# A change to a kernel

A Trainium2 kernel in raw Bass. Each change is traced through the code before it is run; then its result is given, and at the end why.

## The inputs

The reference program's inputs, by name, type and shape:

~~~text
x: float32 [32, 64, 512]
ctx_4096: float32 [32, 64, 512]
g_xattn: float32 [1]
g_ffn: float32 [1]
L0_xattn_Wq: float32 [4096, 512]
L0_xattn_Wk: float32 [1024, 512]
L0_xattn_Wv: float32 [1024, 512]
L0_xattn_Wd: float32 [512, 4096]
L0_ffn_qweight: int32 [512, 384]
L0_ffn_weight_scale: float32 [512, 1]
L0_ffn_weight_zero_point: float32 [512, 1]
L0_ffn_bias: float32 [512]
~~~

## The kernel

This version passes the check below. Parts that the changes do not touch are left out, as marked.

~~~python
from contextlib import ExitStack
import concourse.bass as bass
from concourse import mybir
F32 = mybir.dt.float32
F16 = mybir.dt.float16
I32 = mybir.dt.int32
ALU = mybir.AluOpType
ACT = mybir.ActivationFunctionType
AX = mybir.AxisListType
P = 128
B, S, D = 32, 64, 512
HEADS, GROUPS, DK = 32, 8, 128
HPG = HEADS // GROUPS
KC = D // P
TOKENS = B * S
BT = 512
BLOCKS = TOKENS // BT
TILES = BT // P
BPB = BT // S
PAIRS = HPG // 2
HI, LO = 0, 1
PASSES = ((HI, HI), (HI, LO), (LO, HI))
UNITS = 10
LN_EPS = 1e-5
XN_SCALE = 2.0 ** 8
W_SCALE = 2.0 ** 12
Q_SCALE = 2.0 ** -15
K_SCALE = 2.0 ** -20
P_SCALE = 2.0 ** 10
AV_SCALE = 2.0 ** -10
SCORE_UNSCALE = 1.0 / (XN_SCALE * W_SCALE * Q_SCALE * W_SCALE * W_SCALE * K_SCALE) * DK ** -0.5
Y_UNSCALE = 1.0 / (W_SCALE * W_SCALE * K_SCALE * W_SCALE)
MASKED = -3.0e38
EXPONENT = 0x7F800000
RSQRT_MAGIC = 0x5F3759DF
def build(nc, x, ctxT, wqT, wkT, wvT, wdT, g_x, g_f, qw, w_scale, w_zero, bias, out):
    with ExitStack() as stack:
        def sb(name, shape, dt=F32):
            return stack.enter_context(nc.sbuf_tensor(name, shape, dt))
        def bank(name):
            return stack.enter_context(nc.psum_tensor(name, [P, BT], F32))
        def sem(name):
            return stack.enter_context(nc.semaphore(name))
# ... lines 44 to 67 left out
        ZERO_ROW, SCALE_ROW, BIAS_ROW = range(3)
# ... lines 69 to 98 left out
        rs = sb("rs", [P, 5, TILES])
        rs_t = sb("rs_t", [P, 2, TILES])
        rstd = sb("rstd", [P, TILES])
        x_sum = sb("x_sum", [P, TILES])
        pa = [bank("pa0"), bank("pa1")]
        py = [bank("py0"), bank("py1")]
        av = [bank("av0"), bank("av1")]
# ... lines 106 to 110 left out
        wqkv_ld = sem("wqkv_ld")
# ... lines 112 to 121 left out
        w_red_ok = sem("w_red_ok")
# ... lines 123 to 131 left out
        wv_hi, wv_lo = sem("wv_hi"), sem("wv_lo")
# ... lines 133 to 140 left out
        x_hi, x_lo = sem("x_hi"), sem("x_lo")
        xT_mm = sem("xT_mm")
        xT_ok = sem("xT_ok")
        q_mm, q_hi, q_lo = sem("q_mm"), sem("q_hi"), sem("q_lo")
        k_mm, k_hi, k_lo = sem("k_mm"), sem("k_hi"), sem("k_lo")
        v_mm, v_hi, v_lo = sem("v_mm"), sem("v_hi"), sem("v_lo")
# ... lines 147 to 161 left out
        f_zero, f_scaled, xb_ok, f_out = sem("f_zero"), sem("f_scaled"), sem("xb_ok"), sem("f_out")
        def wait(eng, s, count):
            if not isinstance(count, int) or count > 0:
                eng.wait_ge(s, count)
        def groups(eng, step):
            for tb in range(BLOCKS):
                step(0, tb, True, False)
            with eng.Fori(1, GROUPS - 1) as g:
                for tb in range(BLOCKS):
                    step(g, tb, False, False)
            for tb in range(BLOCKS):
                step(GROUPS - 1, tb, False, True)
        def following(g, tb):
            return (g, tb + 1, 4 * g + tb + 1) if tb + 1 < BLOCKS else (g + 1, 0, 4 * g + BLOCKS)
        def toks(tb):
            return slice(tb * BT, (tb + 1) * BT)
        block = stack.enter_context(nc.Block())
        @block.sync
        def _(sp):
            def load_x(tb):
                sp.dma_start(xacc[:, tb * TILES:(tb + 1) * TILES, :],
                             x[tb * TILES:(tb + 1) * TILES].rearrange("t p d -> p t d")).then_inc(x_ld[tb], 16)
            def load_ctx(tb):
                wait(sp, c_hi, tb - 1)
                wait(sp, c_lo, tb - 1)
                sp.dma_start(c_raw[:, tb % 2, :], ctxT[tb]).then_inc(c_ld[tb], 16)
            def load_qkv(g):
                sp.dma_start(raw_k[:, :, :], wkT[g].rearrange("p (k n) -> p k n", k=KC)).then_inc(wqkv_ld, 16)
                sp.dma_start(raw_q[:, :, :, :], wqT[g].rearrange("p (h k n) -> p h k n", h=HPG, k=KC)).then_inc(wqkv_ld, 16)
                sp.dma_start(raw_v[:, :, :], wvT[g].rearrange("p (k n) -> p k n", k=KC)).then_inc(wqkv_ld, 16)
            def load_d(g):
                sp.dma_start(raw_d[:, :, :], wdT[g].rearrange("p (h n) -> p h n", h=HPG)).then_inc(wd_ld, 16)
            def duplicate_v(m, par):
                sp.wait_ge(v_hi, m + 1)
# ... lines 196 to 198 left out
                        sp.dma_start(v_dup[half * S:(half + 1) * S, par, src::2, :, :],
                                     v_nat[src * S:(src + 1) * S, :, :, :]).then_inc(v_dup_ld[par], 16)
            load_x(0)
            load_ctx(0)
            load_qkv(0)
            sp.dma_start(gates[:, 0:1], g_x.partition_broadcast(P)).then_inc(g_ld, 16)
            sp.dma_start(gates[:, 1:2], g_f.partition_broadcast(P)).then_inc(g_ld, 16)
            load_d(0)
            load_x(1)
            load_ctx(1)
            load_x(2)
# ... lines 210 to 212 left out
            def step(g, tb, first, last):
# ... lines 214 to 216 left out
                if not last and tb == 0:
# ... lines 218 to 220 left out
                    sp.wait_ge(wk_lo, g + 1)
                    sp.wait_ge(wv_hi, g + 1)
                    sp.wait_ge(wv_lo, g + 1)
                    load_qkv(g + 1)
                    sp.wait_ge(wd_hi, 4 * (g + 1))
# ... lines 226 to 231 left out
                    sp.dma_start(ff_rows[:, ZERO_ROW, :], w_zero.partition_broadcast(P)).then_inc(ff_ld, 16)
                    sp.dma_start(ff_rows[:, SCALE_ROW, :], w_scale.partition_broadcast(P)).then_inc(ff_ld, 16)
                    sp.dma_start(ff_rows[:, BIAS_ROW, :], bias.partition_broadcast(P)).then_inc(ff_ld, 16)
                if last and tb > 0:
                    store(tb - 1)
                if not (last and tb == BLOCKS - 1):
                    duplicate_v(m, tbm % 2)
            def store(tb):
                for t in range(tb * TILES, (tb + 1) * TILES):
                    sp.wait_ge(f_out, t + 1)
                    sp.dma_start(out[t], xacc[:, t, :]).then_inc(stored, 16)
            groups(sp, step)
            store(BLOCKS - 1)
            sp.wait_ge(stored, 16 * BLOCKS * TILES)
        @block.gpsimd
        def _(pool):
            pool.memset(ident[:, :], 0.0).then_inc(const_0, 1)
            pool.memset(mask[:, :, :], 0.0).then_inc(const_0, 1)
            pool.wait_ge(const_0, 2)
            pool.affine_select(out=ident[:, :], in_=ident[:, :], compare_op=ALU.not_equal, fill=1.0, base=0,
                               pattern=[[-1, P]], channel_multiplier=1).then_inc(const_ok, 1)
            for half in range(2):
                pool.wait_ge(const_ok, half + 1)
                rows = mask[half * S:(half + 1) * S, 0, :]
                pool.affine_select(out=rows, in_=rows, compare_op=ALU.is_ge, fill=MASKED, base=0,
                                   pattern=[[-1, S]], channel_multiplier=1).then_inc(const_ok, 1)
            def reduce_ctx(tb):
                pool.wait_ge(c_max_ok, tb + 1)
                pool.partition_all_reduce(c_all[:, tb:tb + 1], c_max[:, tb:tb + 1], P,
                                          bass.bass_isa.ReduceOp.max).then_inc(c_red_ok, 1)
            def reduce_w(g):
                pool.wait_ge(w_max_ok, 4 * (g + 1))
                pool.sem_inc(w_max_seen, 1)
                pool.partition_all_reduce(w_all[:, :], w_max[:, :], P,
                                          bass.bass_isa.ReduceOp.max).then_inc(w_red_ok, 1)
            pool.wait_ge(const_ok, 3)
            reduce_ctx(0)
            pool.wait_ge(c_red_ok, 1)
            reduce_w(0)
            pool.wait_ge(w_red_ok, 1)
            reduce_ctx(1)
            def step(g, tb, first, last):
                if first and tb < 2:
                    reduce_ctx(tb + 2)
                if not last and tb == 1:
                    reduce_w(g + 1)
                if last and tb > 0:
                    residual(tb - 1)
            def residual(tb):
                for t in range(tb * TILES, (tb + 1) * TILES):
                    if t == 0:
                        pool.wait_ge(row_ok, 3)
                    pool.wait_ge(xn_ok, BLOCKS * TILES + t + 1)
                    pool.tensor_tensor(xacc[:, t, :], xacc[:, t, :], ff_rows[:, BIAS_ROW, :],
                                       ALU.add).then_inc(xb_ok, 1)
# ... lines 287 to 289 left out
        def _(act):
            def split_ctx(tb):
                act.wait_ge(c_ld[tb], 16)
                act.wait_ge(c_mul_ok, tb + 1)
                act.activation(cT[:, HI, :, toks(tb)], c_raw[:, tb % 2, :].rearrange("p (k n) -> p k n", k=KC),
                               ACT.Copy, scale=c_mul[:, tb:tb + 1]).then_inc(c_hi, 1)
            def split_wq(g, h):
                if h == 0:
                    act.wait_ge(w_mul_ok, g + 1)
                act.activation(wq[:, HI, h, :, :], raw_q[:, h, :, :], ACT.Copy,
                               scale=w_mul[:, 0:1]).then_inc(wq_hi, 1)
            def split_wk(g):
                act.wait_ge(w_mul_ok, g + 1)
                act.activation(wk[:, HI, :, :], raw_k[:, :, :], ACT.Copy, scale=w_mul[:, 1:2]).then_inc(wk_hi, 1)
            def split_wv(g):
                act.activation(wv[:, HI, :, :], raw_v[:, :, :], ACT.Copy, scale=w_mul[:, 2:3]).then_inc(wv_hi, 1)
            def split_wd(g):
                wait(act, y_mm, 16 * g)
                for h in range(HPG):
                    act.activation(wd[:, HI, h, :], raw_d[:, h, :], ACT.Copy, scale=w_mul[:, 3:4]).then_inc(wd_hi, 1)
            def q_part(m, h):
                act.wait_ge(q_mm, 4 * m + h + 1)
                act.activation(q[:, HI, :, h, :], pa[h % 2][:, :].rearrange("p (b s) -> p b s", b=BPB), ACT.Copy,
                               scale=Q_SCALE).then_inc(q_hi, 1)
            def k_part(m):
                act.wait_ge(k_mm, m + 1)
                act.activation(k[:, HI, :], pa[0][:, :], ACT.Copy, scale=K_SCALE).then_inc(k_hi, 1)
            def v_part(m, par):
                act.wait_ge(v_mm, m + 1)
                wait(act, v_dup_ld[1 - par], 32 * (m + par))
                act.activation(v_nat[:, :, HI, :], pa[1][:, :].rearrange("p (t n) -> p t n", t=TILES), ACT.Copy,
                               scale=K_SCALE).then_inc(v_hi, 1)
            def ln_hi(t, summed):
                act.wait_ge(xn_ok, t + 1)
                wait(act, xT_mm, t - 1)
                act.activation(xh[:, t % 2, HI, :], xn[:, t % 2, :], ACT.Copy,
                               accum_out=x_sum[:, t % TILES:t % TILES + 1] if summed else None).then_inc(x_hi, 1)
            def ln_out(t):
                act.wait_ge(xT_mm, t + 1)
                at = t % (BLOCKS * TILES) * P
                act.copy(xT[:, :, :, at:at + P],
                         av[t % 2][:, :].bitcast(F16).rearrange("p (c k n) -> p c k n", c=2, k=KC)).then_inc(xT_ok, 1)
            def exp(n, p):
                act.wait_ge(shifted, 2 * n + p + 1)
                act.activation(sc[:, p, :, :], sc[:, p, :, :], ACT.Exp).then_inc(exp_ok, 1)
            def p_part(n, p):
                act.wait_ge(norm_ok, 2 * n + p + 1)
                act.copy(pr[:, p, :, HI, :], sc[:, p, :, :]).then_inc(p_hi, 1)
            def p_transposed(n, p):
                act.wait_ge(pT_mm, 2 * n + p + 1)
                act.copy(pT[:, :, 2 * p:2 * p + 2, :],
                         pp[:, :].bitcast(F16).rearrange("p (b e s) -> p b e s", b=BPB, e=2)).then_inc(pT_ok, 1)
            def av_part(n, j):
                act.wait_ge(av_mm, 4 * n + j + 1)
                for bb in range(2):
                    at = (2 * j + bb) * S
                    last = act.activation(att[:, HI, :, at:at + S],
                                          av[j % 2][:, bb * 256:(bb + 1) * 256].rearrange("p (h s) -> p h s", h=HPG),
                                          ACT.Copy, scale=AV_SCALE)
                last.then_inc(av_hi, 1)
            def block_tiles(tb, base, summed):
                t0 = base + tb * TILES
                ln_hi(t0, summed)
                for t in range(t0 + 1, t0 + TILES):
                    ln_hi(t, summed)
                    ln_out(t - 1)
                ln_out(t0 + TILES - 1)
            act.wait_ge(g_ld, 32)
            act.activation(tg[:, :], gates[:, :], ACT.Tanh).then_inc(tanh_ok, 1)
            block_tiles(0, 0, False)
            for h in range(HPG):
                split_wq(0, h)
            split_wk(0)
            split_wv(0)
            split_ctx(0)
            for h in range(HPG):
                q_part(0, h)
            k_part(0)
            v_part(0, 0)
            split_ctx(1)
            block_tiles(1, 0, False)
            def step(g, tb, first, last):
                n = 4 * g + tb
                gm, tbm, m = following(g, tb)
                ahead = not (last and tb == BLOCKS - 1)
                if tb == 0:
                    if not first:
                        act.wait_ge(wd_ld, 16 * (g + 1))
                    split_wd(g)
                if ahead:
                    q_part(m, 0)
                    if tb == 2 and not last:
                        split_wq(g + 1, 0)
                exp(n, 0)
                if ahead:
                    q_part(m, 1)
                    if tb == 2 and not last:
                        split_wq(g + 1, 1)
                p_part(n, 0)
                exp(n, 1)
                if ahead:
                    q_part(m, 2)
                    if tb == 2 and not last:
                        split_wq(g + 1, 2)
                if last and tb > 0:
                    block_tiles(tb - 1, BLOCKS * TILES, True)
                p_part(n, 1)
                p_transposed(n, 0)
                if ahead:
                    q_part(m, 3)
                    if tb == 2 and not last:
                        split_wq(g + 1, 3)
                p_transposed(n, 1)
                if ahead:
                    k_part(m)
                    if tb == 2 and not last:
                        split_wk(g + 1)
                av_part(n, 0)
                av_part(n, 1)
                if ahead:
                    v_part(m, tbm % 2)
                    if tb == 2 and not last:
                        split_wv(g + 1)
                av_part(n, 2)
                av_part(n, 3)
                if first and tb < 2:
                    split_ctx(tb + 2)
                    block_tiles(tb + 2, 0, False)
            groups(act, step)
            block_tiles(BLOCKS - 1, BLOCKS * TILES, True)
        @block.vector
        def _(dve):
            def power_of_two(raw, guarded, pow2, inverse, factor, cols, red_ok, grd_ok, pow_ok, inv_ok_, mul_ok, count):
                dve.wait_ge(red_ok, count)
                dve.tensor_scalar(guarded[:, cols], raw[:, cols], 1e-30, None, ALU.max).then_inc(grd_ok, 1)
                dve.wait_ge(grd_ok, count)
                dve.tensor_scalar(pow2[:, cols].bitcast(I32), guarded[:, cols].bitcast(I32), EXPONENT, None,
# ... lines 427 to 429 left out
                dve.wait_ge(inv_ok_, count)
                dve.tensor_scalar(factor[:, cols], inverse[:, cols], W_SCALE, None, ALU.mult).then_inc(mul_ok, 1)
            def ctx_max(tb):
                dve.wait_ge(c_ld[tb], 16)
                dve.tensor_reduce(c_max[:, tb:tb + 1], c_raw[:, tb % 2, :], AX.X, ALU.max,
                                  apply_absolute_value=True).then_inc(c_max_ok, 1)
            def ctx_lo(tb):
                power_of_two(c_all, c_grd, c_pow, c_inv, c_mul, slice(tb, tb + 1),
                             c_red_ok, c_grd_ok, c_pow_ok, c_inv_ok, c_mul_ok, tb + 1)
# ... lines 439 to 443 left out
                                                    scalar=c_mul[:, tb:tb + 1], in1=cT[:, HI, kc, toks(tb)],
                                                    op0=ALU.mult, op1=ALU.subtract)
                last.then_inc(c_lo, 1)
            def weight_max(g):
                dve.wait_ge(wqkv_ld, 48 * (g + 1))
                for i, raw in enumerate((raw_q[:, :, :, :].rearrange("p h k n -> p (h k n)"),
                                         raw_k[:, :, :].rearrange("p k n -> p (k n)"),
                                         raw_v[:, :, :].rearrange("p k n -> p (k n)"),
                                         raw_d[:, :, :].rearrange("p h n -> p (h n)"))):
                    if i == 3:
                        dve.wait_ge(wd_ld, 16 * (g + 1))
                    dve.tensor_reduce(w_max[:, i:i + 1], raw, AX.X, ALU.max,
                                      apply_absolute_value=True).then_inc(w_max_ok, 1)
            def weight_scale(g):
                power_of_two(w_all, w_grd, w_pow, w_inv, w_mul, slice(0, 4),
                             w_red_ok, w_grd_ok, w_pow_ok, w_inv_ok, w_mul_ok, g + 1)
                for i in range(2):
                    dve.tensor_tensor(w_prod[:, i:i + 1], w_pow[:, 2 * i:2 * i + 1], w_pow[:, 2 * i + 1:2 * i + 2],
                                      ALU.mult).then_inc(w_prod_ok, 1)
                dve.wait_ge(w_mul_ok, g + 1)
# ... lines 464 to 477 left out
            def split_wq(g, h):
                dve.wait_ge(wq_hi, 4 * g + h + 1)
                lo_part(wq[:, LO, h, :, :], raw_q[:, h, :, :], w_mul[:, 0:1], wq[:, HI, h, :, :], wq_lo)
            def split_wk(g):
                dve.wait_ge(wk_hi, g + 1)
                lo_part(wk[:, LO, :, :], raw_k[:, :, :], w_mul[:, 1:2], wk[:, HI, :, :], wk_lo)
            def split_wv(g):
                dve.wait_ge(wv_hi, g + 1)
                lo_part(wv[:, LO, :, :], raw_v[:, :, :], w_mul[:, 2:3], wv[:, HI, :, :], wv_lo)
            def split_wd(g):
                for h in range(HPG):
                    dve.wait_ge(wd_hi, 4 * g + h + 1)
                    lo_part(wd[:, LO, h, :], raw_d[:, h, :], w_mul[:, 3:4], wd[:, HI, h, :], wd_lo)
            def q_part(m, h):
                dve.wait_ge(q_hi, 4 * m + h + 1)
                lo_part(q[:, LO, :, h, :], pa[h % 2][:, :].rearrange("p (b s) -> p b s", b=BPB), Q_SCALE,
                        q[:, HI, :, h, :], q_lo)
            def k_part(m):
                dve.wait_ge(k_hi, m + 1)
                lo_part(k[:, LO, :], pa[0][:, :], K_SCALE, k[:, HI, :], k_lo)
            def v_part(m):
                dve.wait_ge(v_hi, m + 1)
                lo_part(v_nat[:, :, LO, :], pa[1][:, :].rearrange("p (t n) -> p t n", t=TILES), K_SCALE,
                        v_nat[:, :, HI, :], v_lo)
# ... lines 502 to 512 left out
            def normalise(n, p):
                dve.wait_ge(exp_ok, 2 * n + p + 1)
                dve.tensor_reduce(row_sum[:, p, :], sc[:, p, :, :], AX.X, ALU.add).then_inc(sum_ok, 1)
                dve.wait_ge(sum_ok, 2 * n + p + 1)
                dve.reciprocal(row_inv[:, p, :], row_sum[:, p, :]).then_inc(inv_ok, 1)
                dve.wait_ge(inv_ok, 2 * n + p + 1)
                dve.scalar_tensor_tensor(out=sc[:, p, :, :], in0=sc[:, p, :, :], scalar=P_SCALE,
                                         in1=row_inv[:, p, :].unsqueeze(2).to_broadcast([P, BPB, S]),
                                         op0=ALU.mult, op1=ALU.mult).then_inc(norm_ok, 1)
            def p_part(n, p):
                dve.wait_ge(p_hi, 2 * n + p + 1)
                dve.tensor_tensor(pr[:, p, :, LO, :], sc[:, p, :, :], pr[:, p, :, HI, :],
                                  ALU.subtract).then_inc(p_lo, 1)
            def av_part(n, j):
                dve.wait_ge(av_hi, 4 * n + j + 1)
                for bb in range(2):
                    at = (2 * j + bb) * S
                    last = dve.scalar_tensor_tensor(
                        out=att[:, LO, :, at:at + S],
                        in0=av[j % 2][:, bb * 256:(bb + 1) * 256].rearrange("p (h s) -> p h s", h=HPG),
                        scalar=AV_SCALE, in1=att[:, HI, :, at:at + S], op0=ALU.mult, op1=ALU.subtract)
                last.then_inc(av_lo, 1)
            def y_part(n, tb, j):
                dve.wait_ge(y_mm, 4 * n + j + 1)
                t = tb * TILES + j
                dve.scalar_tensor_tensor(out=xacc[:, t, :], in0=py[j % 2][:, :], scalar=f_y[:, tb:tb + 1],
                                         in1=xacc[:, t, :], op0=ALU.mult, op1=ALU.add).then_inc(y_ok, 1)
# ... lines 540 to 592 left out
            def ffn_out(t):
                dve.wait_ge(f_mm, t + 1)
                dve.scalar_tensor_tensor(out=xs[:, t % 2, :], in0=ff_rows[:, ZERO_ROW, :],
                                         scalar=x_sum[:, t % TILES:t % TILES + 1],
                                         in1=py[t % 2][:, :], op0=ALU.mult, op1=ALU.add).then_inc(f_zero, 1)
                dve.wait_ge(f_zero, t + 1)
                dve.tensor_tensor(xs[:, t % 2, :], xs[:, t % 2, :], ff_rows[:, SCALE_ROW, :],
                                  ALU.mult).then_inc(f_scaled, 1)
                dve.wait_ge(f_scaled, t + 1)
                dve.wait_ge(xb_ok, t + 1)
                dve.tensor_tensor(xacc[:, t, :], xacc[:, t, :], xs[:, t % 2, :], ALU.add).then_inc(f_out, 1)
            ln_stats(0, False)
            for t in range(TILES):
                ln_tile(t)
            ctx_max(0)
            weight_max(0)
            weight_scale(0)
            for h in range(HPG):
                split_wq(0, h)
# ... lines 612 to 614 left out
            dve.wait_ge(tanh_ok, 1)
            dve.tensor_scalar(tgy[:, :], tg[:, 0:1], Y_UNSCALE, None, ALU.mult).then_inc(tgy_ok, 1)
            dve.wait_ge(tgy_ok, 1)
            ctx_max(1)
            for h in range(HPG):
                q_part(0, h)
            k_part(0)
            v_part(0)
            ctx_lo(1)
            ln_stats(1, False)
            for t in range(TILES, 2 * TILES):
                ln_tile(t)
            def step(g, tb, first, last):
                n = 4 * g + tb
                gm, tbm, m = following(g, tb)
                ahead = not (last and tb == BLOCKS - 1)
                reweigh = tb == 2 and not last
                if first:
                    if tb == 0:
                        dve.wait_ge(const_ok, 3)
                    unscale(g, slice(tb, tb + 1), 2 * (tb + 1))
                elif tb == 0:
                    unscale(g, slice(0, BLOCKS), 2 * BLOCKS + 2 * g)
                scores(n, tb, 0)
                if ahead:
                    q_part(m, 0)
                    if reweigh:
                        split_wq(g + 1, 0)
                scores(n, tb, 1)
                normalise(n, 0)
                if ahead:
                    q_part(m, 1)
                    if reweigh:
                        split_wq(g + 1, 1)
                p_part(n, 0)
                if last and tb > 0:
                    ln_stats(tb - 1, True)
                    for t in range(2):
                        ln_tile((BLOCKS + tb - 1) * TILES + t)
                normalise(n, 1)
                if ahead:
                    q_part(m, 2)
                    if reweigh:
                        split_wq(g + 1, 2)
                if last and tb > 0:
                    for t in range(2, TILES):
                        ln_tile((BLOCKS + tb - 1) * TILES + t)
                p_part(n, 1)
                if ahead:
                    q_part(m, 3)
                    if reweigh:
                        split_wq(g + 1, 3)
                    k_part(m)
                    if reweigh:
                        split_wk(g + 1)
                if tb == 0:
                    split_wd(g)
                if tb == 1 and not last:
                    weight_max(g + 1)
                if first and tb < 2:
                    ctx_max(tb + 2)
                av_part(n, 0)
                av_part(n, 1)
                if ahead:
                    v_part(m)
                    if reweigh:
                        split_wv(g + 1)
                if tb == 1 and not last:
                    weight_scale(g + 1)
                if last and tb == 0:
                    ffn_weights()
                av_part(n, 2)
                av_part(n, 3)
                if first and tb < 2:
                    ctx_lo(tb + 2)
                    ln_stats(tb + 2, False)
                if last and tb > 0:
                    for t in range(TILES):
                        ffn_out((tb - 1) * TILES + t)
                for j in range(TILES):
                    if first and tb < 2:
                        ln_tile((tb + 2) * TILES + j)
                    y_part(n, tb, j)
            groups(dve, step)
            ln_stats(BLOCKS - 1, True)
            for t in range(TILES):
                ln_tile((2 * BLOCKS - 1) * TILES + t)
            for t in range(TILES):
                ffn_out((BLOCKS - 1) * TILES + t)
        @block.tensor
        def _(pe):
            def product(out, stationary, moving, count):
                for i in range(count):
                    for a, b in PASSES:
                        last = pe.matmul(out, stationary(a, i), moving(b, i),
                                         start=(i == 0 and (a, b) == PASSES[0]),
                                         stop=(i == count - 1 and (a, b) == PASSES[-1]))
                return last
            def q_unit(gm, tbm, m, h, in_first):
                pe.wait_ge(wq_hi, 4 * gm + h + 1)
                pe.wait_ge(wq_lo, 4 * gm + h + 1)
                if h == 0:
                    if in_first:
                        pe.wait_ge(xT_ok, TILES * (tbm + 1))
                    wait(pe, k_hi, m)
                    wait(pe, k_lo, m)
# ... lines 721 to 723 left out
                else:
                    pe.wait_ge(q_hi, 4 * m + h - 1)
                    pe.wait_ge(q_lo, 4 * m + h - 1)
                product(pa[h % 2][:, :], lambda a, i: wq[:, a, h, i, :], lambda b, i: xT[:, b, i, toks(tbm)],
                        KC).then_inc(q_mm, 1)
            def k_unit(gm, tbm, m, in_first):
                pe.wait_ge(wk_hi, gm + 1)
                pe.wait_ge(wk_lo, gm + 1)
                if in_first:
                    pe.wait_ge(c_hi, tbm + 1)
                    pe.wait_ge(c_lo, tbm + 1)
                pe.wait_ge(q_hi, 4 * m + 3)
                pe.wait_ge(q_lo, 4 * m + 3)
                product(pa[0][:, :], lambda a, i: wk[:, a, i, :], lambda b, i: cT[:, b, i, toks(tbm)],
                        KC).then_inc(k_mm, 1)
            def v_unit(gm, tbm, m):
                pe.wait_ge(wv_hi, gm + 1)
                pe.wait_ge(wv_lo, gm + 1)
                pe.wait_ge(q_hi, 4 * m + 4)
                pe.wait_ge(q_lo, 4 * m + 4)
                for t in range(TILES):
                    at = tbm * BT + t * P
                    last = product(pa[1][:, t * P:(t + 1) * P], lambda a, i: cT[:, a, i, at:at + P],
                                   lambda b, i: wv[:, b, i, :], KC)
                last.then_inc(v_mm, 1)
            def score_unit(n, p):
                pe.wait_ge(q_hi, 4 * n + 2 * p + 2)
                pe.wait_ge(q_lo, 4 * n + 2 * p + 2)
                if p == 0:
                    pe.wait_ge(k_hi, n + 1)
                    pe.wait_ge(k_lo, n + 1)
                wait(pe, s_masked, 2 * n + p)
                for b in range(BPB):
                    for a, c in PASSES:
# ... lines 758 to 809 left out
            def ffn_unit(t, y_before):
                if t == 0:
                    pe.wait_ge(ffw_ok, 4)
                pe.wait_ge(xT_ok, BLOCKS * TILES + t + 1)
                if t % TILES < 2:
                    pe.wait_ge(y_ok, y_before)
                else:
                    pe.wait_ge(f_zero, t - 1)
                for i in range(KC):
                    for a in (HI, LO):
                        last = pe.matmul(py[t % 2][:, :], xT[:, a, i, t * P:(t + 1) * P], ff_w[:, i, :],
# ... lines 821 to 824 left out
                ln_transpose(t, 0)
            for h in range(HPG):
                q_unit(0, 0, 0, h, True)
            k_unit(0, 0, 0, True)
            v_unit(0, 0, 0)
            for t in range(TILES, 2 * TILES):
                ln_transpose(t, 0)
            def step(g, tb, first, last):
                n = 4 * g + tb
                gm, tbm, m = following(g, tb)
                ahead = not (last and tb == BLOCKS - 1)
                in_first = first and tbm > 0
                score_unit(n, 0)
                if ahead:
                    q_unit(gm, tbm, m, 0, in_first)
                score_unit(n, 1)
                if ahead:
                    q_unit(gm, tbm, m, 1, in_first)
                    q_unit(gm, tbm, m, 2, in_first)
                if last and tb > 0:
                    for t in range(TILES):
                        ln_transpose((BLOCKS + tb - 1) * TILES + t, 4 * n)
                p_transpose(n, 0)
                if ahead:
                    q_unit(gm, tbm, m, 3, in_first)
                p_transpose(n, 1)
                if ahead:
                    k_unit(gm, tbm, m, in_first)
                if first and tb > 0 and tb < 3:
                    pe.wait_ge(xT_ok, (tb + 2) * TILES)
                elif first and tb == 0:
                    pe.wait_ge(xT_ok, 2 * TILES)
                elif last and tb > 0:
                    pe.wait_ge(xT_ok, (BLOCKS + tb) * TILES)
                av_unit(n, tb % 2, 0)
                av_unit(n, tb % 2, 1)
                if ahead:
                    v_unit(gm, tbm, m)
                av_unit(n, tb % 2, 2)
                av_unit(n, tb % 2, 3)
                if last and tb > 0:
                    for t in range(TILES):
                        ffn_unit((tb - 1) * TILES + t, 4 * n)
                    pe.wait_ge(f_zero, tb * TILES)
                y_unit(g, n, 0)
                y_unit(g, n, 1)
                if first and tb < 2:
                    ln_transpose((tb + 2) * TILES, 4 * n + 4)
                y_unit(g, n, 2)
                if first and tb < 2:
                    ln_transpose((tb + 2) * TILES + 1, 4 * n + 4)
                y_unit(g, n, 3)
                if first and tb < 2:
                    ln_transpose((tb + 2) * TILES + 2, 4 * n + 4)
                    ln_transpose((tb + 2) * TILES + 3, 4 * n + 4)
            groups(pe, step)
            for t in range(TILES):
                ln_transpose((2 * BLOCKS - 1) * TILES + t, 4 * BLOCKS * GROUPS)
            for t in range((BLOCKS - 1) * TILES, BLOCKS * TILES):
                ffn_unit(t, 4 * BLOCKS * GROUPS)
def kernel(**inputs):
    import numpy as np
    import concourse.bacc as bacc
# ... lines 888 to 905 left out
    args = [nc.dram_tensor(f"in_{name}", v.shape, mybir.dt.from_np(v.dtype), kind="ExternalInput").ap()
            for name, v in laid.items()]
    result = nc.dram_tensor("out_x", (BLOCKS * TILES, P, D), F32, kind="ExternalOutput").ap()
# ... lines 909 to 912 left out
~~~

## The check

Each version is built for the chip and then run in the instruction-level simulator with its race detector on. The run must end, and the outputs must be finite and agree with the reference within bounds. A version can fail by a data race, a semaphore race, a deadlock, NaN or inf, wrong values, a read of memory that it has not written, or a refusal by the build. The simulator fills memory that was never written with NaN and refuses most reads of bytes that still belong to an earlier tile. The race detector takes semaphore waits and drains, with what follows from them, as order. Queue order serves between TensorE's matmuls and transposes, except in the row-tile case below; on another engine it does not order a compute instruction's write after an earlier compute instruction's read, whatever the distance. It also counts as data races, when nothing orders them, two engines on one PSUM bank and 32-partition quadrant, reads included; two matmuls from different row tiles of one tiling mode into one bank and quadrant; and two Pool instructions in which different Q7 cores both read or both write the same 16 partitions, the cores being counted from each operand's start partition. A wait on an engine's compute instruction covers its earlier compute instructions. Most reads of SBUF or PSUM bytes last written under another tensor's name are refused, padding included.

## Change 1, to the kernel above

~~~diff
--- before.py
+++ after.py
@@ -99,7 +99,7 @@
         rs = sb("rs", [P, 5, TILES])
         rs_t = sb("rs_t", [P, 2, TILES])
         rstd = sb("rstd", [P, TILES])
-        x_sum = sb("x_sum", [P, TILES])
+        x_sum = sb("x_sum", [P, BLOCKS * TILES])
         pa = [bank("pa0"), bank("pa1")]
         py = [bank("py0"), bank("py1")]
         av = [bank("av0"), bank("av1")]
@@ -199,11 +199,11 @@
                         sp.dma_start(v_dup[half * S:(half + 1) * S, par, src::2, :, :],
                                      v_nat[src * S:(src + 1) * S, :, :, :]).then_inc(v_dup_ld[par], 16)
             load_x(0)
-            load_ctx(0)
             load_qkv(0)
+            load_d(0)
             sp.dma_start(gates[:, 0:1], g_x.partition_broadcast(P)).then_inc(g_ld, 16)
             sp.dma_start(gates[:, 1:2], g_f.partition_broadcast(P)).then_inc(g_ld, 16)
-            load_d(0)
+            load_ctx(0)
             load_x(1)
             load_ctx(1)
             load_x(2)
@@ -232,8 +232,8 @@
                     sp.dma_start(ff_rows[:, ZERO_ROW, :], w_zero.partition_broadcast(P)).then_inc(ff_ld, 16)
                     sp.dma_start(ff_rows[:, SCALE_ROW, :], w_scale.partition_broadcast(P)).then_inc(ff_ld, 16)
                     sp.dma_start(ff_rows[:, BIAS_ROW, :], bias.partition_broadcast(P)).then_inc(ff_ld, 16)
-                if last and tb > 0:
-                    store(tb - 1)
+                if last and tb > 1:
+                    store(tb - 2)
                 if not (last and tb == BLOCKS - 1):
                     duplicate_v(m, tbm % 2)
             def store(tb):
@@ -241,6 +241,7 @@
                     sp.wait_ge(f_out, t + 1)
                     sp.dma_start(out[t], xacc[:, t, :]).then_inc(stored, 16)
             groups(sp, step)
+            store(BLOCKS - 2)
             store(BLOCKS - 1)
             sp.wait_ge(stored, 16 * BLOCKS * TILES)
         @block.gpsimd
@@ -265,15 +266,15 @@
                 pool.partition_all_reduce(w_all[:, :], w_max[:, :], P,
                                           bass.bass_isa.ReduceOp.max).then_inc(w_red_ok, 1)
             pool.wait_ge(const_ok, 3)
+            reduce_w(0)
+            pool.wait_ge(w_red_ok, 1)
             reduce_ctx(0)
             pool.wait_ge(c_red_ok, 1)
-            reduce_w(0)
-            pool.wait_ge(w_red_ok, 1)
             reduce_ctx(1)
             def step(g, tb, first, last):
-                if first and tb < 2:
-                    reduce_ctx(tb + 2)
-                if not last and tb == 1:
+                if first and tb in (1, 2):
+                    reduce_ctx(tb + 1)
+                if not last and tb == (2 if first else 1):
                     reduce_w(g + 1)
                 if last and tb > 0:
                     residual(tb - 1)
@@ -323,7 +324,7 @@
                 act.wait_ge(xn_ok, t + 1)
                 wait(act, xT_mm, t - 1)
                 act.activation(xh[:, t % 2, HI, :], xn[:, t % 2, :], ACT.Copy,
-                               accum_out=x_sum[:, t % TILES:t % TILES + 1] if summed else None).then_inc(x_hi, 1)
+                               accum_out=x_sum[:, t - BLOCKS * TILES:t - BLOCKS * TILES + 1] if summed else None).then_inc(x_hi, 1)
             def ln_out(t):
                 act.wait_ge(xT_mm, t + 1)
                 at = t % (BLOCKS * TILES) * P
@@ -354,67 +355,78 @@
                     ln_hi(t, summed)
                     ln_out(t - 1)
                 ln_out(t0 + TILES - 1)
+            def next_weights(g, part):
+                if part == 0:
+                    for h in range(HPG):
+                        split_wq(g, h)
+                else:
+                    split_wk(g)
+                    split_wv(g)
+            block_tiles(0, 0, False)
             act.wait_ge(g_ld, 32)
             act.activation(tg[:, :], gates[:, :], ACT.Tanh).then_inc(tanh_ok, 1)
-            block_tiles(0, 0, False)
-            for h in range(HPG):
-                split_wq(0, h)
-            split_wk(0)
-            split_wv(0)
+            next_weights(0, 0)
+            next_weights(0, 1)
             split_ctx(0)
-            for h in range(HPG):
-                q_part(0, h)
+            q_part(0, 0)
+            q_part(0, 1)
+            ln_hi(TILES, False)
+            q_part(0, 2)
+            ln_hi(TILES + 1, False)
+            ln_out(TILES)
+            q_part(0, 3)
+            ln_hi(TILES + 2, False)
+            ln_out(TILES + 1)
             k_part(0)
+            ln_hi(TILES + 3, False)
+            ln_out(TILES + 2)
             v_part(0, 0)
-            split_ctx(1)
-            block_tiles(1, 0, False)
+            ln_out(TILES + 3)
             def step(g, tb, first, last):
                 n = 4 * g + tb
                 gm, tbm, m = following(g, tb)
                 ahead = not (last and tb == BLOCKS - 1)
+                reweigh = tb == 2 and not last
+                ln = (tb + 2) * TILES if first and tb < 2 else (BLOCKS + tb - 1) * TILES if last and tb > 0 else None
+                if ahead:
+                    q_part(m, 0)
+                exp(n, 0)
                 if tb == 0:
                     if not first:
                         act.wait_ge(wd_ld, 16 * (g + 1))
                     split_wd(g)
                 if ahead:
-                    q_part(m, 0)
-                    if tb == 2 and not last:
-                        split_wq(g + 1, 0)
-                exp(n, 0)
-                if ahead:
                     q_part(m, 1)
-                    if tb == 2 and not last:
-                        split_wq(g + 1, 1)
                 p_part(n, 0)
                 exp(n, 1)
                 if ahead:
                     q_part(m, 2)
-                    if tb == 2 and not last:
-                        split_wq(g + 1, 2)
-                if last and tb > 0:
-                    block_tiles(tb - 1, BLOCKS * TILES, True)
                 p_part(n, 1)
+                if first and tb < 3:
+                    split_ctx(tb + 1)
+                if ahead:
+                    q_part(m, 3)
                 p_transposed(n, 0)
                 if ahead:
-                    q_part(m, 3)
-                    if tb == 2 and not last:
-                        split_wq(g + 1, 3)
+                    k_part(m)
                 p_transposed(n, 1)
-                if ahead:
-                    k_part(m)
-                    if tb == 2 and not last:
-                        split_wk(g + 1)
                 av_part(n, 0)
                 av_part(n, 1)
                 if ahead:
                     v_part(m, tbm % 2)
-                    if tb == 2 and not last:
-                        split_wv(g + 1)
                 av_part(n, 2)
+                if reweigh:
+                    next_weights(g + 1, 0)
+                if ln is not None:
+                    ln_hi(ln, last)
                 av_part(n, 3)
-                if first and tb < 2:
-                    split_ctx(tb + 2)
-                    block_tiles(tb + 2, 0, False)
+                if reweigh:
+                    next_weights(g + 1, 1)
+                if ln is not None:
+                    for t in range(ln + 1, ln + TILES):
+                        ln_hi(t, last)
+                        ln_out(t - 1)
+                    ln_out(ln + TILES - 1)
             groups(act, step)
             block_tiles(BLOCKS - 1, BLOCKS * TILES, True)
         @block.vector
@@ -444,12 +456,15 @@
                                                     scalar=c_mul[:, tb:tb + 1], in1=cT[:, HI, kc, toks(tb)],
                                                     op0=ALU.mult, op1=ALU.subtract)
                 last.then_inc(c_lo, 1)
-            def weight_max(g):
-                dve.wait_ge(wqkv_ld, 48 * (g + 1))
+            def weight_max(g, which):
+                if 0 in which:
+                    dve.wait_ge(wqkv_ld, 48 * (g + 1))
                 for i, raw in enumerate((raw_q[:, :, :, :].rearrange("p h k n -> p (h k n)"),
                                          raw_k[:, :, :].rearrange("p k n -> p (k n)"),
                                          raw_v[:, :, :].rearrange("p k n -> p (k n)"),
                                          raw_d[:, :, :].rearrange("p h n -> p (h n)"))):
+                    if i not in which:
+                        continue
                     if i == 3:
                         dve.wait_ge(wd_ld, 16 * (g + 1))
                     dve.tensor_reduce(w_max[:, i:i + 1], raw, AX.X, ALU.max,
@@ -593,7 +608,7 @@
             def ffn_out(t):
                 dve.wait_ge(f_mm, t + 1)
                 dve.scalar_tensor_tensor(out=xs[:, t % 2, :], in0=ff_rows[:, ZERO_ROW, :],
-                                         scalar=x_sum[:, t % TILES:t % TILES + 1],
+                                         scalar=x_sum[:, t:t + 1],
                                          in1=py[t % 2][:, :], op0=ALU.mult, op1=ALU.add).then_inc(f_zero, 1)
                 dve.wait_ge(f_zero, t + 1)
                 dve.tensor_tensor(xs[:, t % 2, :], xs[:, t % 2, :], ff_rows[:, SCALE_ROW, :],
@@ -604,8 +619,8 @@
             ln_stats(0, False)
             for t in range(TILES):
                 ln_tile(t)
+            weight_max(0, range(4))
             ctx_max(0)
-            weight_max(0)
             weight_scale(0)
             for h in range(HPG):
                 split_wq(0, h)
@@ -615,20 +630,21 @@
             dve.wait_ge(tanh_ok, 1)
             dve.tensor_scalar(tgy[:, :], tg[:, 0:1], Y_UNSCALE, None, ALU.mult).then_inc(tgy_ok, 1)
             dve.wait_ge(tgy_ok, 1)
+            q_part(0, 0)
+            ln_stats(1, False)
+            for h in range(1, HPG):
+                q_part(0, h)
+                ln_tile(TILES + h - 1)
+            k_part(0)
+            ln_tile(2 * TILES - 1)
+            v_part(0)
             ctx_max(1)
-            for h in range(HPG):
-                q_part(0, h)
-            k_part(0)
-            v_part(0)
-            ctx_lo(1)
-            ln_stats(1, False)
-            for t in range(TILES, 2 * TILES):
-                ln_tile(t)
             def step(g, tb, first, last):
                 n = 4 * g + tb
                 gm, tbm, m = following(g, tb)
                 ahead = not (last and tb == BLOCKS - 1)
                 reweigh = tb == 2 and not last
+                ln = (tb + 2) * TILES if first and tb < 2 else (BLOCKS + tb - 1) * TILES if last and tb > 0 else None
                 if first:
                     if tb == 0:
                         dve.wait_ge(const_ok, 3)
@@ -638,69 +654,63 @@
                 scores(n, tb, 0)
                 if ahead:
                     q_part(m, 0)
-                    if reweigh:
-                        split_wq(g + 1, 0)
                 scores(n, tb, 1)
                 normalise(n, 0)
                 if ahead:
                     q_part(m, 1)
-                    if reweigh:
-                        split_wq(g + 1, 1)
                 p_part(n, 0)
-                if last and tb > 0:
-                    ln_stats(tb - 1, True)
-                    for t in range(2):
-                        ln_tile((BLOCKS + tb - 1) * TILES + t)
+                if first and tb in (1, 2):
+                    ctx_max(tb + 1)
                 normalise(n, 1)
                 if ahead:
                     q_part(m, 2)
-                    if reweigh:
-                        split_wq(g + 1, 2)
-                if last and tb > 0:
-                    for t in range(2, TILES):
-                        ln_tile((BLOCKS + tb - 1) * TILES + t)
                 p_part(n, 1)
+                if first and tb < 3:
+                    ctx_lo(tb + 1)
+                if reweigh and not first:
+                    weight_scale(g + 1)
+                if last and tb > 1:
+                    for t in range(TILES):
+                        ffn_out((tb - 2) * TILES + t)
                 if ahead:
                     q_part(m, 3)
-                    if reweigh:
-                        split_wq(g + 1, 3)
-                    k_part(m)
-                    if reweigh:
-                        split_wk(g + 1)
                 if tb == 0:
                     split_wd(g)
-                if tb == 1 and not last:
-                    weight_max(g + 1)
-                if first and tb < 2:
-                    ctx_max(tb + 2)
+                if ahead:
+                    k_part(m)
+                if reweigh and first:
+                    weight_max(g + 1, range(4))
+                if ln is not None:
+                    ln_stats(ln // TILES % BLOCKS, last)
                 av_part(n, 0)
                 av_part(n, 1)
                 if ahead:
                     v_part(m)
+                if reweigh and first:
+                    weight_scale(g + 1)
+                for j in range(TILES):
+                    if ln is not None:
+                        ln_tile(ln + j)
+                    y_part(n, tb, j)
+                    if j < 2:
+                        av_part(n, j + 2)
+                    if tb == 1 and not first and not last:
+                        weight_max(g + 1, ((0,), (1, 2), (3,), ())[j])
                     if reweigh:
-                        split_wv(g + 1)
-                if tb == 1 and not last:
-                    weight_scale(g + 1)
+                        if j < 2:
+                            split_wq(g + 1, 2 * j)
+                            split_wq(g + 1, 2 * j + 1)
+                        elif j == 2:
+                            split_wk(g + 1)
+                            split_wv(g + 1)
                 if last and tb == 0:
                     ffn_weights()
-                av_part(n, 2)
-                av_part(n, 3)
-                if first and tb < 2:
-                    ctx_lo(tb + 2)
-                    ln_stats(tb + 2, False)
-                if last and tb > 0:
-                    for t in range(TILES):
-                        ffn_out((tb - 1) * TILES + t)
-                for j in range(TILES):
-                    if first and tb < 2:
-                        ln_tile((tb + 2) * TILES + j)
-                    y_part(n, tb, j)
             groups(dve, step)
             ln_stats(BLOCKS - 1, True)
             for t in range(TILES):
                 ln_tile((2 * BLOCKS - 1) * TILES + t)
-            for t in range(TILES):
-                ffn_out((BLOCKS - 1) * TILES + t)
+            for t in range((BLOCKS - 2) * TILES, BLOCKS * TILES):
+                ffn_out(t)
         @block.tensor
         def _(pe):
             def product(out, stationary, moving, count):
@@ -736,16 +746,18 @@
                 pe.wait_ge(q_lo, 4 * m + 3)
                 product(pa[0][:, :], lambda a, i: wk[:, a, i, :], lambda b, i: cT[:, b, i, toks(tbm)],
                         KC).then_inc(k_mm, 1)
-            def v_unit(gm, tbm, m):
-                pe.wait_ge(wv_hi, gm + 1)
-                pe.wait_ge(wv_lo, gm + 1)
-                pe.wait_ge(q_hi, 4 * m + 4)
-                pe.wait_ge(q_lo, 4 * m + 4)
-                for t in range(TILES):
+            def v_unit(gm, tbm, m, tiles):
+                if 0 in tiles:
+                    pe.wait_ge(wv_hi, gm + 1)
+                    pe.wait_ge(wv_lo, gm + 1)
+                    pe.wait_ge(q_hi, 4 * m + 4)
+                    pe.wait_ge(q_lo, 4 * m + 4)
+                for t in tiles:
                     at = tbm * BT + t * P
                     last = product(pa[1][:, t * P:(t + 1) * P], lambda a, i: cT[:, a, i, at:at + P],
                                    lambda b, i: wv[:, b, i, :], KC)
-                last.then_inc(v_mm, 1)
+                if TILES - 1 in tiles:
+                    last.then_inc(v_mm, 1)
             def score_unit(n, p):
                 pe.wait_ge(q_hi, 4 * n + 2 * p + 2)
                 pe.wait_ge(q_lo, 4 * n + 2 * p + 2)
@@ -813,8 +825,7 @@
                 pe.wait_ge(xT_ok, BLOCKS * TILES + t + 1)
                 if t % TILES < 2:
                     pe.wait_ge(y_ok, y_before)
-                else:
-                    pe.wait_ge(f_zero, t - 1)
+                wait(pe, f_zero, t - 1)
                 for i in range(KC):
                     for a in (HI, LO):
                         last = pe.matmul(py[t % 2][:, :], xT[:, a, i, t * P:(t + 1) * P], ff_w[:, i, :],
@@ -825,15 +836,19 @@
                 ln_transpose(t, 0)
             for h in range(HPG):
                 q_unit(0, 0, 0, h, True)
+                if h >= 2:
+                    ln_transpose(TILES + h - 2, 0)
             k_unit(0, 0, 0, True)
-            v_unit(0, 0, 0)
-            for t in range(TILES, 2 * TILES):
-                ln_transpose(t, 0)
+            ln_transpose(TILES + 2, 0)
+            v_unit(0, 0, 0, range(TILES))
+            ln_transpose(TILES + 3, 0)
             def step(g, tb, first, last):
                 n = 4 * g + tb
                 gm, tbm, m = following(g, tb)
                 ahead = not (last and tb == BLOCKS - 1)
                 in_first = first and tbm > 0
+                ln = (tb + 2) * TILES if first and tb < 2 else (BLOCKS + tb - 1) * TILES if last and tb > 0 else None
+                ffn = last and tb > 1
                 score_unit(n, 0)
                 if ahead:
                     q_unit(gm, tbm, m, 0, in_first)
@@ -841,47 +856,48 @@
                 if ahead:
                     q_unit(gm, tbm, m, 1, in_first)
                     q_unit(gm, tbm, m, 2, in_first)
-                if last and tb > 0:
+                if ffn:
                     for t in range(TILES):
-                        ln_transpose((BLOCKS + tb - 1) * TILES + t, 4 * n)
+                        ffn_unit((tb - 2) * TILES + t, 4 * n)
+                if ahead:
+                    q_unit(gm, tbm, m, 3, in_first)
                 p_transpose(n, 0)
                 if ahead:
-                    q_unit(gm, tbm, m, 3, in_first)
+                    k_unit(gm, tbm, m, in_first)
                 p_transpose(n, 1)
                 if ahead:
-                    k_unit(gm, tbm, m, in_first)
-                if first and tb > 0 and tb < 3:
-                    pe.wait_ge(xT_ok, (tb + 2) * TILES)
-                elif first and tb == 0:
-                    pe.wait_ge(xT_ok, 2 * TILES)
-                elif last and tb > 0:
-                    pe.wait_ge(xT_ok, (BLOCKS + tb) * TILES)
+                    v_unit(gm, tbm, m, range(TILES // 2))
+                if first and tb < 3:
+                    pe.wait_ge(xT_ok, (tb + 2) * TILES if tb < 2 else BLOCKS * TILES)
+                elif last and tb > 1:
+                    pe.wait_ge(xT_ok, (BLOCKS + tb - 1) * TILES)
                 av_unit(n, tb % 2, 0)
                 av_unit(n, tb % 2, 1)
                 if ahead:
-                    v_unit(gm, tbm, m)
+                    v_unit(gm, tbm, m, range(TILES // 2, TILES))
+                if ffn:
+                    pe.wait_ge(f_zero, (tb - 1) * TILES)
+                y_unit(g, n, 0)
                 av_unit(n, tb % 2, 2)
+                y_unit(g, n, 1)
                 av_unit(n, tb % 2, 3)
-                if last and tb > 0:
-                    for t in range(TILES):
-                        ffn_unit((tb - 1) * TILES + t, 4 * n)
-                    pe.wait_ge(f_zero, tb * TILES)
-                y_unit(g, n, 0)
-                y_unit(g, n, 1)
-                if first and tb < 2:
-                    ln_transpose((tb + 2) * TILES, 4 * n + 4)
+                if ln is not None:
+                    ln_transpose(ln, 4 * n + 4)
                 y_unit(g, n, 2)
-                if first and tb < 2:
-                    ln_transpose((tb + 2) * TILES + 1, 4 * n + 4)
+                if ln is not None:
+                    ln_transpose(ln + 1, 4 * n + 4)
                 y_unit(g, n, 3)
-                if first and tb < 2:
-                    ln_transpose((tb + 2) * TILES + 2, 4 * n + 4)
-                    ln_transpose((tb + 2) * TILES + 3, 4 * n + 4)
+                if ln is not None:
+                    ln_transpose(ln + 2, 4 * n + 4)
+                    ln_transpose(ln + 3, 4 * n + 4)
             groups(pe, step)
-            for t in range(TILES):
-                ln_transpose((2 * BLOCKS - 1) * TILES + t, 4 * BLOCKS * GROUPS)
+            for t in range((BLOCKS - 2) * TILES, (BLOCKS - 1) * TILES):
+                ffn_unit(t, 4 * BLOCKS * GROUPS)
             for t in range((BLOCKS - 1) * TILES, BLOCKS * TILES):
-                ffn_unit(t, 4 * BLOCKS * GROUPS)
+                ln_transpose(BLOCKS * TILES + t, 4 * BLOCKS * GROUPS)
+                if t > (BLOCKS - 1) * TILES:
+                    ffn_unit(t - 1, 4 * BLOCKS * GROUPS)
+            ffn_unit(BLOCKS * TILES - 1, 4 * BLOCKS * GROUPS)
 def kernel(**inputs):
     import numpy as np
     import concourse.bacc as bacc
~~~

### Trace

1. The diff in order.
 - `x_sum` grows from 4 to 16 columns.
 - SP: `load_d(0)` moves before `load_ctx(0)`; stores lag one block more, with `store(BLOCKS - 2)` at the end.
 - Pool: `reduce_w(0)` comes first; ctx reductions move to tb 1 and 2, and the first `reduce_w(1)` to tb 2.
 - ACT: `accum_out` index; startup interleaved with tiles 4 to 7; `next_weights`, `split_wd`, `split_ctx` and `ln_hi`/`ln_out` moved.
 - DVE: `weight_max` takes `which`; `ffn_out` reads `x_sum[:, t:t + 1]` and lags two blocks; ln, y and av parts are interleaved; the tail changes.
 - PE: `v_unit` in halves (bank pa1); `ffn_unit` always waits on `f_zero`; k, v, y, av and transpose units reordered; the tail changes.

2. `x_sum`: ACT writes column t - 16 for t = 16..31, so 0..15. DVE reads column t for t = 0..15. The growth is 48 bytes per partition. Indices agree. PE's `xT_ok` wait leads to `f_mm` and so to DVE, covering the accumulator write.

3. Do the Pool reductions still have order between them? `reduce_w(0)` is followed by `w_red_ok` 1, and `reduce_ctx(0)` by `c_red_ok` 1. `reduce_ctx(2)` waits `c_max_ok` 3. DVE issues `ctx_max(2)` in step (0,1), after `ctx_lo(1)` in step (0,0), whose `power_of_two` waits `c_red_ok` 2. `reduce_w(1)` waits `w_max_ok` 8, after `ctx_lo(3)` and `c_red_ok` 4. Each pair is ordered, by Pool's own wait or through DVE.

4. Context blocks. `load_ctx(2)` needs `c_hi` and `c_lo` at 1, both met at startup; `load_ctx(3)` needs 2, from `split_ctx(1)` and `ctx_lo(1)` in step (0,0). Where SP issues these two loads is left out. Nothing DVE or ACT needs before `ctx_lo(1)` depends on `v_dup`, so either placement moves. `k_unit` for tbm 1 waits `c_lo` 2; DVE reaches that after `p_part(0, 1)`, which needs no `p_transpose`. This closes.

5. Weights. In step tb 2 the last use of `wq`, `wk` and `wv` of group g is q, k and v for m = 4g+3. ACT has waited `q_mm`, `k_mm` and `v_mm` for that m before `next_weights(g + 1, 0)`, so the overwrites follow the reads. `split_wq` with h = 0 waits `w_mul_ok` g+2. DVE issues `weight_scale` earlier in the same step: after `p_part(n, 1)` in middle groups, after `v_part` in group 0. `w_max_ok` rises by four per group with `which` = (0,), (1, 2), (3,), (). The counts match.

6. `v_unit` halves. `v_mm` rises only with tile 3. Each tile's product opens with `start` and is complete before the next opens in pa1, so a cleared bit touches no open sum. The intervening av products use av banks. Fine.

7. Interleaved tail of a step, at (7,1): `ln` = 16, n = 29. DVE runs `ln_tile(16)`, `y_part` 0, `av_part` 2, `ln_tile(17)`, `y_part` 1, `av_part` 3. ACT runs `av_part` 2, `ln_hi(16)`, `av_part` 3, `ln_hi(17)`, `ln_out(16)`. PE runs y0, av2, y1, av3, transpose 16. `ln_hi(17)` needs `xT_mm` 16, already there. `ln_hi(18)` needs 17, from transpose 16, which follows DVE's `av_part` 3. That part comes before `ln_tile(18)`, so the chain moves. Bodies of `ln_tile`, `ln_transpose` and `y_unit` are left out.

8. FFN inside the last group. At tb 2 PE issues `ffn_unit` 0..3; unit 2 waits `f_zero` 1 and unit 3 waits `f_zero` 2. DVE issues `ffn_out` 0..3 after `p_part(n, 1)`. Its earlier `q_part(m, 2)` needs `q_unit` 2, ahead of `ffn_unit` 0 on PE. This step proceeds. At tb 3 units 4..7 behave likewise, and `f_zero` ends the groups at 8.

9. Tail after `groups`. PE:
 - `for t in range((BLOCKS - 2) * TILES, (BLOCKS - 1) * TILES): ffn_unit(t, ...)` issues units 8, 9, 10, 11.
 - Only then does the loop reach `ln_transpose(BLOCKS * TILES + t, ...)` with t = 12, tile 28.
 With `wait(pe, f_zero, t - 1)`, unit 8 needs 7, unit 9 needs 8, and unit 10 needs 9. The ninth increment is `ffn_out(8)`.

10. DVE in the tail runs `ln_stats(3, True)`, then `ln_tile(28)` to `ln_tile(31)`, and only then `for t in range((BLOCKS - 2) * TILES, BLOCKS * TILES): ffn_out(t)`, from t = 8. Can DVE finish the four tiles without tile 28's transpose? ACT runs `block_tiles(3, 16, True)`, where `ln_hi(t)` has `wait(act, xT_mm, t - 1)`. `ln_hi(28)` needs 27 and `ln_hi(29)` needs 28, both met. `ln_hi(30)` needs 29, which is the transpose of tile 28.

11. Does DVE wait for `ln_hi(30)`? The body of `ln_tile` is left out. The low half `xh[:, 0, LO, :]` of tile 30 is the rest after the high half, counted by `x_lo`. ACT's printed code never makes it, and TensorE has no SBUF write port (the Trainium skill, "SBUF — State Buffer"). Pool's printed work holds nothing of the kind. That leaves DVE, where the only LN calls are `ln_stats` and `ln_tile`. In the tail all of them precede `ffn_out(8)`. The low half of tile 30 must follow its high half, so DVE waits for `x_hi` of tile 30 before `ffn_out(8)`, even if the low part lags inside `ln_tile`.

12. The circle: PE at `ffn_unit(10)` waits for `f_zero` 9. DVE cannot reach `ffn_out(8)` before tile 30's high half. ACT at `ln_hi(30)` waits for `xT_mm` 29. `ln_transpose(28)` stands behind `ffn_unit(10)` in PE's queue. In the version before, PE transposed tiles 28..31 before any tail `ffn_unit`. MATMULs start in program order (the Trainium skill, "TensorE: Matmul & The Clock Gate"), and a sequencer blocked on a wait issues nothing behind it, so no timing opens the circle.

13. Remaining places. Final stores wait on `f_out` and stop with the rest. `xs` is reused by `ffn_out(t)` after the add of t - 2, covered by DVE's own wait on `f_zero` for t - 1. Whether the hidden `ln_stats` touches `xs` cannot be seen.

14. Weighing: the circle in step 12 is met on every schedule. It rests on one inference about the hidden `ln_tile`, which the printed queues force. No printed line shows an earlier race. The forecast is a deadlock in the tail: PE at `f_zero` 9, ACT at `xT_mm` 29, DVE inside the LN tiles.

Verdict before the run: it deadlocks (chance of passing: 4 in 100).

### Result

The version deadlocked.

~~~text
DeadlockException: Deadlock detected!
simulate(): machine quiescent with 25 timeline(s) still parked — deadlock:
  core 0 I-1063: parked on SemWait { wait: SyncWait { sync_type: semaphore, id: 151, ant_name: Some("xT_mm"), wait_mode: sem_ge_imm, wait_value: Some(29), wait_reg: None }, receive_overhead_ns: 8 }
  core 0 I-218: parked on SemWait { wait: SyncWait { sync_type: semaphore, id: 186, ant_name: Some("f_out"), wait_mode: sem_ge_imm, wait_value: Some(9), wait_reg: None }, receive_overhead_ns: 0 }
  core 0 I-2669: parked on SemWait { wait: SyncWait { sync_type: semaphore, id: 149, ant_name: Some("x_hi"), wait_mode: sem_ge_imm, wait_value: Some(31), wait_reg: None }, receive_overhead_ns: 7 }
  core 0 I-313: parked on SemWait { wait: SyncWait { sync_type: semaphore, id: 148, ant_name: Some("xn_ok"), wait_mode: sem_ge_imm, wait_value: Some(32), wait_reg: None }, receive_overhead_ns: 35 }
  core 0 I-6887: parked on SemWait { wait: SyncWait { sync_type: semaphore, id: 183, ant_name: Some("f_zero"), wait_mode: sem_ge_imm, wait_value: Some(9), wait_reg: None }, receive_overhead_ns: 29 }
[cut]
~~~

## Trying a fix

Steps 9 to 12 found this circle: PE parks at `f_zero` 9 in `ffn_unit(10)`, ACT at `xT_mm` 29, DVE at `x_hi` 31. `ffn_out(8)` must precede the tail tiles; moving block 2's four outputs keeps PE's new order.

~~~diff
--- before.py
+++ after.py
@@ -707,8 +707,10 @@
                     ffn_weights()
             groups(dve, step)
+            for t in range((BLOCKS - 2) * TILES, (BLOCKS - 1) * TILES):
+                ffn_out(t)
             ln_stats(BLOCKS - 1, True)
             for t in range(TILES):
                 ln_tile((2 * BLOCKS - 1) * TILES + t)
-            for t in range((BLOCKS - 2) * TILES, BLOCKS * TILES):
+            for t in range((BLOCKS - 1) * TILES, BLOCKS * TILES):
                 ffn_out(t)
         @block.tensor
~~~

`ffn_out(8)` to `ffn_out(11)` need only finished tiles 24 to 27, so units 8 to 11 drain and transpose 28 issues. Units 12 and 13 need `f_zero` 11 and 12, already there; unit 14 needs 13, after tile 31, whose high half needs only transpose 29. The order `ffn_out` then `ln_stats` already occurs in step (7,3). Races in left-out bodies, hidden by the deadlock, are the main risk. Chance of passing: 80 in 100.

The patched version passed the check.

The run confirms the cure in the simulator; nothing was run on a chip. It does not prove "`ffn_out(8)` must precede the tail tiles": transposes 28 and 29 ahead of unit 10 would also do, by tracing. Both "only" claims are too strong: `ffn_out` also waits for `f_mm` and `xb_ok`, and `ln_hi(31)` for `xn_ok` 32. PE's order stays; on DVE the tail's layer-norm work now queues behind four outputs.

## Why change 1 failed

The rule comes from the code: each queue stops at its wait, so the tail stands still when every increment that is needed lies behind another stopped wait. In the kernel before the change, PE issued all four tail transposes before its tail `ffn_unit` calls, which protected these lines. A chip would hang too by the same waits (not run); the Trainium skill, "Debugging Trainium Hangs", names unsatisfiable semaphore waits as a cause.

The trace in hindsight. The forecast was right, and steps 9 to 12 decided it. Step 1 is false in "`ffn_unit` always waits on `f_zero`": `wait` emits nothing for a count of 0 or less, so units 0 and 1 have no such wait. Step 12 is false in placing ACT at `ln_hi(30)`: `block_tiles` calls `ln_out(28)` first, which also waits for `xT_mm` 29, so ACT stops there and `ln_hi(30)` stands behind it. The message fits either place, and the circle still closes through transpose 28. Step 11 inferred the wait of the hidden `ln_tile`, and the message's `x_hi` wait bears it out. Steps 4 and 7 leaned on left-out lines. The run got as far as the tail, so the reordered groups of steps 3 to 8 hold no deadlock. The patched version keeps those groups and passes the check, which settles the doubt about `xs` in step 13 for the simulator.

To carry over. When a software-pipelined loop's epilogue is reordered on one queue, walk the epilogue on every queue with the semaphore values left by the loop. Check that no increment a wait needs stands behind a wait that depends on it.
